# A change to a kernel

A Trainium2 kernel in raw Bass for eight cores. Each change is traced through the code before it is run; then its result is given, and at the end why.

## The inputs

From the reference program:

~~~python
kernel_name = 'mk_seq_postln_d1_jaxref_1024_1b75bf'
~~~

The reference program's inputs, by name, type and shape, before any split over the cores:

~~~text
L0_attn_x: float32 [8, 2048, 1024]
L0_attn_wq_w: float32 [1024, 1024]
L0_attn_wq_b: float32 [1024]
L0_attn_wk_w: float32 [1024, 1024]
L0_attn_wk_b: float32 [1024]
L0_attn_wv_w: float32 [1024, 1024]
L0_attn_wv_b: float32 [1024]
L0_attn_wo_w: float32 [1024, 1024]
L0_attn_wo_b: float32 [1024]
L0_ffn_wqkv: float32 [2, 1024, 1536]
L0_ffn_q_scale: float32 [2, 64]
L0_ffn_k_scale: float32 [2, 64]
L0_ffn_wo: float32 [2, 512, 1024]
L0_ffn_ln_g: float32 [2, 1024]
L0_ffn_ln_b: float32 [2, 1024]
L0_ffn_w1: float32 [2, 1024, 5460]
L0_ffn_b1: float32 [2, 5460]
L0_ffn_w2: float32 [2, 2730, 1024]
L0_ffn_b2: float32 [2, 1024]
~~~

## The kernel

This version passes the check below. Parts that the changes do not touch are left out, as marked.

~~~python
import contextlib
import collections
import itertools
import numpy as np
import ml_dtypes
import concourse.bass as bass
import concourse.mybir as mybir
from concourse.bass_utils import run_bass_kernel_spmd
F32 = mybir.dt.float32
BF16 = mybir.dt.bfloat16
AF = mybir.ActivationFunctionType
ALU = mybir.AluOpType
AX = mybir.AxisListType
BF = ml_dtypes.bfloat16
D = 1024
T = 2048
NT = T // 128
NF = D // 128
NP = 8
HD = 64
GSCALE = HD ** -0.5
LP = 4
WIN = 512
NW = T // WIN
HID = 2730
HIDP = 2816
NHC = HIDP // 128
QK_SCALE = 8.0
GOFF = 60.0
LOFF = 36.0
MASKED = -30000.0
SHUF_SWAP = [i ^ 1 for i in range(32)]
def _pair_perm():
    pp = np.empty(HD, np.int64)
    pp[0::2] = np.arange(32)
    pp[1::2] = np.arange(32) + 32
    return pp
def host_constants():
# ... lines 39 to 48 left out
    c["g_cos"] = np.tile(cos64, (2, 1)).astype(np.float32)
    c["g_sin"] = np.tile(sin64, (2, 1)).astype(np.float32)
# ... lines 51 to 57 left out
    def inter(even, odd):
        out = np.empty((64, T))
        out[0::2] = even; out[1::2] = odd
        return np.tile(out, (2, 1)).astype(np.float32)
# ... lines 62 to 70 left out
    ones2 = np.zeros((128, 128), np.float32)
# ... lines 72 to 75 left out
def prep_weights(inp):
# ... lines 77 to 79 left out
    def rows(a, k):
        m = a.shape[1]
        return np.ascontiguousarray(a.reshape(k, 128, m).transpose(1, 0, 2).reshape(128, k * m))
    def spread(v):
        return np.ascontiguousarray(np.broadcast_to(np.asarray(v).reshape(1, -1), (128, np.asarray(v).size)))
    wq = np.asarray(inp["L0_attn_wq_w"])[:, gperm]
    wk = np.asarray(inp["L0_attn_wk_w"])[:, gperm]
    wv = np.asarray(inp["L0_attn_wv_w"])
# ... lines 88 to 98 left out
    for l in range(2):
# ... lines 100 to 103 left out
        qs = np.tile(np.asarray(inp["L0_ffn_q_scale"][l])[perm], 2)
        ks = np.tile(np.asarray(inp["L0_ffn_k_scale"][l])[perm], 2)
# ... lines 106 to 118 left out
        w2p[:HID] = np.asarray(inp["L0_ffn_w2"][l])
        w[f"l{l}_w2"] = rows(w2p, NHC)
        w[f"l{l}_b2"] = spread(inp["L0_ffn_b2"][l])
    return w
class Step:
    def __init__(self):
        self.tr = self.qk = self.nk = self.mlp = self.w2 = None
        self.av, self.segs, self.done, self.ex = [], [], [], []
MM = {"V": 8, "K": 8, "Q": 8, "s": 1, "W": 8, "X": 8, "v": 8, "k": 8, "q": 8, "o": 4, "h": 8, "Y": 8}
PAIR_JOBS = [("K", 0), ("K", 1), ("s", 4), ("K", 2), ("s", 5), ("K", 3), ("s", 6), ("Q", 0), ("s", 7), ("Q", 1), ("s", 0),
             ("Q", 2), ("s", 1), ("Q", 3), ("s", 2), ("s", 3)]
LAYER_TILES = [[(4, 0, 0, 512)], [(5, 128, 0, 384), (7, 384, 384, 128)], [(6, 256, 0, 256), (1, 0, 256, 256)],
               [(3, 0, 0, 512)], [(2, 0, 0, 384), (0, 0, 384, 128)]]
def layer_units(w):
    if w > 0:
        return LAYER_TILES
    return [LAYER_TILES[0], LAYER_TILES[1], LAYER_TILES[2][:1]]
class Plan:
    def __init__(self):
        self.steps, self.jobs, self.units, self.chunks = [], [], [], []
        self.queue, self.open, self.pend = [], None, []
        self.later = collections.defaultdict(list)
        self.ended, self.banks = {}, []
        self.wide, self.turn = False, 0
        self.norms = []
        self.lns = []
        self.load()
        self.attention()
        self.layer(0)
        self.layer(1)
        self.index = {j: g for g, j in enumerate(self.jobs)}
    def bank(self, job):
        if self.wide:
            self.turn = (self.turn + 1) % 4
            return 4 + self.turn
        return 13 - max(6, self.banks[-1]) if self.banks else 6
    def now(self):
        return len(self.steps)
    def push(self, kind, l, a, b, ready=0):
        self.queue.append((ready, (kind, l, a, b)))
        self.queue.sort(key=lambda j: "ho".find(j[1][0]) % 3)
    def step(self, mm=0, qk=None, tr=None, mlp=None, w2=None, nk=None):
        s = Step()
        now = self.now()
        s.tr, s.qk, s.mlp, s.w2, s.nk = tr, qk, mlp, w2, nk
        while mm > 0:
            if self.open is None:
                i = next((i for i, (ready, _) in enumerate(self.queue) if ready <= now), None)
                if i is None or (len(s.done) > 1 and not self.wide):
                    break
                job = self.queue.pop(i)[1]
                self.open = [len(self.jobs), 0, MM[job[0]]]
                self.jobs.append(job)
                self.banks.append(self.bank(job))
            g, m0, end = self.open
            m1 = end if self.jobs[g][0] == "h" else min(end, m0 + mm)
            s.segs.append((g, m0, m1))
            mm -= 2 if self.jobs[g][0] == "h" else m1 - m0
            if m1 == end:
                s.done.append(g)
                self.open = None
            else:
                self.open[1] = m1
        if qk is not None:
            self.pend.append(qk)
        first = qk is not None and self.pend and self.units[self.pend[0]][2] and self.units[self.pend[0]][0] > 0
        while len(self.pend) > (3 if first else 2) or (qk is None and nk is None and self.pend and not s.av):
            s.av.append(self.pend.pop(0))
            first = False
        s.ex = self.later.pop(now, [])
        if self.lns and self.lns[0][0] <= now:
            _, l, t = self.lns[0]
            if t < 2 or ("h", l, t - 2, 0) in self.ended:
                self.lns.pop(0)
                s.ex.append(("L2", l + 1, t))
                self.push("h", l, t, 0, now + (3 if t < 12 else 2))
        self.steps.append(s)
        for g in s.done:
            self.ended[self.jobs[g]] = now
            self.follow(self.jobs[g], now)
        for u in s.av:
            if self.units[u][-1]:
                self.closed(self.units[u][0], now)
        return s
    def mm_left(self):
        return sum(2 if j[0] == "h" else MM[j[0]] for _, j in self.queue) + (self.open[2] - self.open[1] if self.open else 0)
    def follow(self, job, now):
        kind, l, a, b = job
        if kind == "s" and b == 3:
            self.later[now + 1].append(("G1", 0, a))
            self.later[now + 3].append(("G2", 0, a))
        elif kind == "W" and b == 1:
            self.later[now + 1].append(("L1", 0, a))
            self.later[now + 3].append(("L2", 0, a))
            self.push("X", 0, a, 0, now + 6)
        elif kind == "o" and b == 1:
            self.later[now + (4 if a < 12 else 3)].append(("L1", l + 1, a))
            self.lns.append((now + (6 if a < 12 else 5), l, a))
        elif kind in "kq":
            self.later[now + 1].append(("SQ", l, job))
            if kind == "q":
                self.norms.append((now + 2, l, a, b))
    def closed(self, n, now):
        kind, l, a, b = self.chunks[n]
        if kind == "g" and a == NP - 1:
            for t in range(4 * b, 4 * b + 4):
                for h in range(2):
                    self.push("W", 0, t, h, now + (8 if b < 3 else 4))
        elif kind == "l" and b == LP - 1 and a < NW - 1:
            for i in range(4):
                for h in range(2):
                    self.push("o", l, 4 * a + i, h, now + 3 + 4 * i)
    def load(self):
        for i in range(NT + 1):
# ... lines 233 to 242 left out
            while self.queue:
                self.step(8)
        for t in range(4):
            self.push("V", 0, t, 1)
            if t < 2:
                self.push("s", 0, 0, 7 - 4 * t)
        while self.queue:
            self.step(8)
    def attention(self):
        for p in range(NP):
            if p < 4:
                for t in range(4 * p + 4, min(4 * p + 8, NT)):
                    self.push("V", 0, t, 1)
            if p < NP - 1:
                for kind, c in PAIR_JOBS:
                    self.push(kind, 0, p + 1, c)
            total = self.mm_left()
            given = 0
            for j in range(4):
                n = len(self.chunks)
                self.chunks.append(("g", 0, p, j))
                for kt in range(NT):
                    u = len(self.units)
                    self.units.append((n, kt, kt == 0, kt == NT - 1))
                    s = 16 * j + kt
                    if p < NP - 1:
                        want = min(total, -(-total * (s + 1) // 56))
                        self.step(want - given, qk=u)
                        given = want
                    else:
                        self.step(5, qk=u)
            assert p == NP - 1 or self.mm_left() == 0, (p, self.mm_left())
        while self.pend:
            self.step(8)
    def window_jobs(self, l, w):
        for c in range(LP):
            self.push("k", l, w, c)
            self.push("q", l, w, c)
            if c > 0 and c < 3:
                self.push("v", l, w, 2 * c - 2)
                self.push("v", l, w, 2 * c - 1)
    def norm(self, mm):
        if self.norms and self.norms[0][0] <= self.now():
            _, l, w, c = self.norms.pop(0)
            u = len(self.units)
            self.units.append((None, (l, w, c), False, False))
            self.later[self.now() + 1].append(("F", l, (w, c)))
            self.ended[("n", l, w, c)] = self.now()
            self.step(mm, nk=u)
# ... lines 292 to 348 left out
    def unit_ready(self, l, w, c):
        need = ("n", l, w, c)
        if self.wide and self.open is not None or ("v", l, w, 3) not in self.ended:
            return False
        return need in self.ended and self.ended[need] + 2 < self.now()
class Sems:
    def __init__(self, nc, es):
        self.nc, self.es = nc, es
    def add(self, *names):
        for n in names:
            self.__setattr__(n, self.es.enter_context(self.nc.semaphore(n)))
class Mem:
    pass
class Count:
    def __init__(self):
        self.n = 0
    def up(self):
        self.n += 1
        return 1
def build_nc():
    nc = bass.Bass("TRN2", target_bir_lowering=False)
    X = nc.dram_tensor("x", [T, D], F32, kind="ExternalInput").ap()
    OUT = nc.dram_tensor("out", [T, D], F32, kind="ExternalOutput").ap()
    dins = {}
    def din(name, shape, dt=F32):
        dins[name] = nc.dram_tensor(name, list(shape), dt, kind="ExternalInput").ap()
# ... lines 375 to 387 left out
    spill_x2 = nc.dram_tensor("spill_x2", [T, D], F32, kind="Internal").ap()
    spill_x3 = nc.dram_tensor("spill_x3", [T, D], F32, kind="Internal").ap()
    spill_x1 = [nc.dram_tensor(f"spill_x1{l}", [T + 1, D], F32, kind="Internal").ap() for l in range(2)]
    plan = Plan()
    JOBS, INDEX, UNITS, CHUNKS, STEPS = plan.jobs, plan.index, plan.units, plan.chunks, plan.steps
    before, last, evicted, nv, ns = [], {}, [], 0, 0
    for g, job in enumerate(JOBS):
        before.append(last.get(plan.banks[g]))
        last[plan.banks[g]] = g
        if job[0] in "hY":
# ... lines 398 to 403 left out
    NU = len(UNITS)
# ... lines 405 to 413 left out
    NM = len(mlp_order[0])
    def mlp_pair(i):
        if i < 9:
            return i % 3, i - 3 if i >= 3 else None
        p = (i - 9) % 4
        if i - 9 >= 4:
            return p, i - 4
        return p, 6 + p if p < 3 else None
# ... lines 422 to 424 left out
    with es:
        KB = 1024
        base = 3
        arena = es.enter_context(nc.sbuf_tensor("ARENA", [128, (207 - base) * KB // 4], F32)).ap()
        s = Sems(nc, es)
        m = Mem()
        def at(kb, elems, dt, p0=0, pn=128):
            size = 4 if dt == F32 else 2
            e0 = int((kb - base) * KB) // size
            return arena.bitcast(dt)[p0:p0 + pn, e0:e0 + elems]
        def small(name, cols, dt=F32):
            return es.enter_context(nc.sbuf_tensor(name, [128, cols], dt)).ap()
        ident = small("ident_s", 128, BF16)
        tri = small("tri_s", 512, BF16)
        ones2 = small("ones2_s", 128, BF16)
        bqk = small("bqk_s", 4 * NP)
# ... lines 441 to 453 left out
        PS = es.enter_context(nc.psum_tensor("PS", [128, 4096], F32)).ap()
        PSB = PS.bitcast(BF16)
        def bank(b, n=1):
            return PS[:, b * 512:(b + n) * 512]
        def bank16(b):
            return PSB[:, b * 1024:(b + 1) * 1024]
# ... lines 460 to 463 left out
        m.XIN = [at(83 + 4 * i, D, F32) for i in range(4)]
# ... lines 465 to 467 left out
        m.WV = [at(131 + 8 * i, NF * 512, BF16) for i in range(2)]
        m.WO = at(131, NF * D, BF16)
        m.COS, m.SIN = at(147, T, F32), at(155, T, F32)
        m.XR = [at(147 + 4 * i, D, F32) for i in range(4)]
        m.WQK = [at(163 + 4 * i, NF * 256, BF16) for i in range(2)]
        m.XB = [at(163 + 2 * i, D, BF16) for i in range(2)]
        m.BO = at(167, D, F32)
        m.TA = [at(171 + 4 * i, 512, F32) for i in range(2)]
        m.TB = [at(173 + 4 * i, 512, F32) for i in range(2)]
        m.SQ = [at(179 + i, 512, BF16) for i in range(2)]
        m.P = [at(181 + 2 * i, D, BF16) for i in range(3)]
        m.RAB = [at(187 + 4 * i, 1024, F32) for i in range(2)]
        m.RA = [at(187 + 4 * i, 512, F32) for i in range(2)]
        m.RB = [at(189 + 4 * i, 512, F32) for i in range(2)]
        m.R = [at(195 + 2 * i, 512, F32) for i in range(2)]
        m.BV = at(199, D, F32)
        m.LQK = at(35, NF * D, BF16)
        m.LV = at(51, NF * 512, BF16)
        m.LO = at(59, 4 * D, BF16)
# ... lines 487 to 517 left out
        D_x = [s.D_x0, s.D_x1, s.D_x2, s.D_x3]
# ... lines 519 to 529 left out
        def exps(u):
            kind, l, a, b = CHUNKS[UNITS[u][0]]
            if valued[u] % 4 < 3:
                return m.P[valued[u] % 4]
            return P4[2 if kind == "l" else int(a >= 4)]
        def job_done(e, *job):
            e.wait_ge(s.T_pj, INDEX[job] + 1)
        def job_evicted(e, g):
            eng, n = evicted[g]
            if eng == "V":
                e.wait_ge(s.V_pj, n)
            else:
                e.wait_ge(s.S_pj, n)
        rope = {j: r for r, j in enumerate(j for j in JOBS if j[0] in "KQ")}
        rope_job = {r: j for j, r in rope.items()}
        def rope_index(p, idx):
            return rope[("Q", 0, p, idx) if idx < 4 else ("K", 0, p, idx - 4)]
        def lrope(l, w, r):
            return 32 * l + 8 * w + r
        def tab_ready(e, l, w):
            e.wait_ge(D_tab[w], 16 * ((2 * l + 1 + (w == 3)) if w % 2 else l + 1))
        def sums_used(e, n):
            if n < 32:
                e.wait_ge(s.P_ot, n + 1)
            else:
                e.wait_ge(s.V_ot, n - 31)
        def ln_index(stage, t):
            return 16 * stage + t
        def after_w2(e, l):
            e.wait_ge(s.T_w2, 16 * (l + 1))
        def sync_program(e):
            for i in range(2):
                e.dma_start(out=m.XIN[i], in_=X[i * 128:(i + 1) * 128, :]).then_inc(D_x[i], 16)
            e.dma_start(out=ident, in_=dins["ident"]).then_inc(s.D_c, 16)
            e.dma_start(out=tri, in_=dins["tri"]).then_inc(s.D_c, 16)
            e.dma_start(out=ones2, in_=dins["ones2"]).then_inc(s.D_c, 16)
            e.dma_start(out=bqk, in_=dins["bqk"]).then_inc(s.D_c, 16)
            for i in range(2, 4):
                e.dma_start(out=m.XIN[i], in_=X[i * 128:(i + 1) * 128, :]).then_inc(D_x[i], 16)
            e.dma_start(out=m.BV, in_=dins["bv"]).then_inc(s.D_bv, 16)
            for l in range(2):
                e.dma_start(out=sc[l], in_=dins[f"l{l}_sc"]).then_inc(s.D_sc, 16)
                e.dma_start(out=m.SR[l], in_=dins[f"l{l}_sr"]).then_inc(s.D_sc, 16)
            e.dma_start(out=m.COS, in_=dins["g_cos"]).then_inc(s.D_cs, 16)
            e.dma_start(out=m.SIN, in_=dins["g_sin"]).then_inc(s.D_cs, 16)
            for i in range(4, NT):
                e.wait_ge(s.V_xc, i - 3)
                e.dma_start(out=m.XIN[i % 4], in_=X[i * 128:(i + 1) * 128, :]).then_inc(D_x[i % 4], 16)
            for l in range(2):
                e.dma_start(out=spill_x1[l][0:1, 512:1024], in_=dins["zrow"]).then_inc(s.D_z, 16)
            e.wait_ge(s.T_av, 384)
            e.dma_start(out=m.TAB[0], in_=dins["xpos"][0]).then_inc(s.D_tab0, 16)
            job_done(e, "Q", 0, NP - 1, 3)
            e.dma_start(out=m.BO, in_=dins["bo"]).then_inc(s.D_bo, 16)
            e.wait_ge(s.V_rb, 64)
            for t in range(4):
                e.dma_start(out=m.XR[t], in_=X[t * 128:(t + 1) * 128, :]).then_inc(D_xr[t], 16)
            for t in range(NT):
                e.wait_ge(s.V_ln, ln_index(0, t) + 1)
                e.dma_start(out=spill_x2[t * 128:(t + 1) * 128, :], in_=m.XR[t % 4]).then_inc(D_st[t % 4], 16)
                if t + 4 < NT:
                    e.wait_ge(s.P_xb, t + 1)
                    e.wait_ge(D_st[t % 4], 16 * (t // 4 + 1))
                    e.dma_start(out=m.XR[t % 4], in_=X[(t + 4) * 128:(t + 5) * 128, :]).then_inc(D_xr[t % 4], 16)
            for l in range(2):
                sync_layer(e, l)
            for i in range(4):
                e.wait_ge(D_st[i], 16 * 12)
            for i in range(3):
                e.wait_ge(D_ms[i], 16 * (12 if i == 0 else 10))
        def sync_layer(e, l):
# ... lines 601 to 622 left out
            for w in range(NW):
# ... lines 624 to 626 left out
                for t in range(4 * w, 4 * w + 4):
                    e.wait_ge(s.V_pj, evicted[INDEX[("o", l, t, 1)]][1])
                    e.dma_start(out=spill_x1[l][t * 128 + 1:(t + 1) * 128 + 1, :], in_=m.XR[t % 4]).then_inc(D_st[t % 4], 16)
                    e.wait_ge(D_st[t % 4], 16 * (k0 + t // 4 + 1))
                    if t == 0:
                        e.wait_ge(s.D_z, 32)
# ... lines 633 to 646 left out
            for t in range(NT):
# ... lines 648 to 656 left out
                if t + 3 < NT:
# ... lines 658 to 660 left out
                    e.dma_start(out=m.XM[t % 3], in_=spill_x1[l][(t + 3) * 128 + 1:(t + 4) * 128 + 1, :]).then_inc(D_mx[t % 3], 16)
                if l == 1 and t + 4 < NT:
                    e.wait_ge(s.P_xr, 32 + t + 1)
                    e.dma_start(out=m.X2R[t % 4], in_=spill_x2[(t + 4) * 128:(t + 5) * 128, :]).then_inc(D_y[t % 4], 16)
        def gpsimd_program(e):
            own, sq, xr, xb = Count(), Count(), Count(), Count()
            e.dma_start(out=m.WV[0], in_=dins["wv"][0]).then_inc(s.D_wv0, 16)
            e.dma_start(out=m.WQK[0], in_=dins["wqk"][0]).then_inc(s.D_qk0, 16)
            e.memset(m.Vall[:, :, 64:128], 1.0).then_inc(s.P_one, 1)
            e.dma_start(out=m.WV[1], in_=dins["wv"][1]).then_inc(s.D_wv1, 16)
            e.dma_start(out=m.WQK[1], in_=dins["wqk"][1]).then_inc(s.D_qk1, 16)
            normed = {}
            added = {}
            mtile = [0, 0]
            w1_next = [4, 4]
            for now, st in enumerate(STEPS):
                if st.qk is not None:
                    n, i = UNITS[st.qk][:2]
                    kind, l, a, b = CHUNKS[n]
                    if kind == "g" and b == 0 and i == 3:
                        gpsimd_weights(e, a)
                    if kind == "g" and a == NP - 1 and b == 0 and i == 6:
                        for t in range(4):
                            e.wait_ge(s.D_bo, 16)
                            e.wait_ge(D_xr[t], 16)
                            e.tensor_tensor(m.XR[t], m.XR[t], m.BO, ALU.add).then_inc(s.P_xr, xr.up())
                    if kind == "l" and b == 0 and i == 0 and a < NW - 1:
                        gpsimd_fold(e, l, a + 1)
                for g in st.done:
                    kind, l, a, b = JOBS[g]
                    if kind in "KQ":
                        r = rope[JOBS[g]]
                        dst = (m.KT if kind == "K" else m.QT)[a % 2][:, b * 512:(b + 1) * 512]
                        e.wait_ge(s.V_ra, r + 1)
                        e.wait_ge(s.V_rb, r + 1)
                        e.tensor_tensor(dst, m.TA[r % 2], m.TB[r % 2], ALU.add).then_inc(s.P_kq, 1)
                        if r >= 2:
                            k0, _, p0, c0 = rope_job[r - 2]
                            job_done(e, "s", 0, p0, c0 + (4 if k0 == "K" else 0))
                        e.wait_ge(s.P_kq, r + 1)
                        e.tensor_tensor(m.SQ[r % 2], dst, dst, ALU.mult).then_inc(s.P_sq, sq.up())
                    elif kind in "kq":
                        r = lrope(l, a, 2 * b + (kind == "q"))
                        tab = m.TAB[a][:, (1536 if kind == "k" else 512):(2048 if kind == "k" else 1024)]
                        e.wait_ge(s.V_ta, r + 1)
                        job_evicted(e, g)
                        e.wait_ge(s.P_tab, 8 * l + 2 * (a + 1))
                        if r >= 4:
                            e.wait_ge(s.V_kq, r - 3)
                        e.tensor_tensor(m.TR[r % 4], m.TB[r % 2], tab, ALU.mult).then_inc(s.P_own, own.up())
                        e.wait_ge(s.P_own, own.n)
                        e.tensor_tensor(m.TR[r % 4], m.TA[r % 2], m.TR[r % 4], ALU.add).then_inc(s.P_ab, 1)
# ... lines 713 to 725 left out
                for n, h in normed.pop(now, []):
# ... lines 727 to 729 left out
                    if h == 0:
                        e.tensor_tensor(oa, m.RA[n % 2][0:64, :], m.R[n % 2][0:64, :], ALU.mult).then_inc(s.P_own, own.up())
                    else:
                        e.wait_ge(s.P_own, own.n)
                        e.wait_ge(s.P_sq, sq.n)
                        e.wait_ge(s.P_xr, xr.n)
                        e.wait_ge(s.P_xb, xb.n)
                        e.tensor_tensor(ob, m.RB[n % 2][64:128, :], m.R[n % 2][64:128, :], ALU.mult).then_inc(s.P_ot, 1)
                        e.wait_ge(s.P_ot, n + 1)
                for what, stage, t in st.ex:
                    if what == "L2" and stage == 0:
                        e.wait_ge(s.V_ln, ln_index(0, t) + 1)
                        if t >= 2:
                            job_done(e, "X", 0, t - 2, 0)
                        e.tensor_copy(m.XB[t % 2], m.XR[t % 4]).then_inc(s.P_xb, xb.up())
                        if t + 4 < NT:
                            added.setdefault(now + 3, []).append(t + 4)
                for t in added.pop(now, []):
                    e.wait_ge(D_xr[t % 4], 16 * (t // 4 + 1))
                    e.tensor_tensor(m.XR[t % 4], m.XR[t % 4], m.BO, ALU.add).then_inc(s.P_xr, xr.up())
                if st.mlp is not None:
                    l, cc, b = st.mlp
# ... lines 752 to 763 left out
                if st.w2 is not None:
# ... lines 765 to 773 left out
                    else:
                        e.tensor_tensor(m.XM[t % 3], m.XM[t % 3], m.B2, ALU.add).then_inc(s.P_own, own.up())
                        e.wait_ge(D_y[t % 4], 16 * (t // 4 + 1))
                        e.wait_ge(s.P_own, own.n)
# ... lines 778 to 783 left out
        def gpsimd_weights(e, p):
            if p + 2 < NP:
                job_done(e, "Q", 0, p, 3)
                e.dma_start(out=m.WQK[p % 2], in_=dins["wqk"][p + 2]).then_inc(D_qk[p % 2], 16)
            if p == 3:
                job_done(e, "V", 0, 15, 1)
                e.dma_start(out=m.WO, in_=dins["wo"]).then_inc(s.D_wo, 16)
            if p == 4:
                e.wait_ge(s.T_av, 256)
                e.dma_start(out=m.LQK, in_=dins["l0_wqk"]).then_inc(s.D_lw, 16)
                e.dma_start(out=m.LV, in_=dins["l0_wv"]).then_inc(s.D_lw, 16)
        def gpsimd_layer(e, l):
            if l == 0:
                job_done(e, "W", 0, 15, 1)
            else:
                after_w2(e, 0)
            gpsimd_fold(e, l, 0)
            e.memset(m.vall[:, :, 64:128], 1.0).then_inc(s.P_lone, 1)
        def gpsimd_fold(e, l, w):
            e.wait_ge(s.D_sc, 64)
            tab_ready(e, l, w)
            for k in (3, 1):
                tab = m.TAB[w][:, k * 512:(k + 1) * 512]
                e.tensor_scalar(tab, tab, sc[l][:, k:k + 1], None, ALU.mult).then_inc(s.P_tab, 1)
        def tensor_program(e):
            mtile = [0, 0]
            e.wait_ge(s.D_c, 64)
            for st in STEPS:
                if st.tr is not None:
                    i = st.tr
                    e.wait_ge(s.V_xc, i + 1)
                    if i >= 2:
                        e.wait_ge(s.S_xt, i - 1)
                    for c in range(NF):
                        k = e.transpose(bank16(i % 2)[:, c * 128:(c + 1) * 128], m.XC[i % 3][:, c * 128:(c + 1) * 128], ident)
                    k.then_inc(s.T_tr, 1)
                if st.qk is not None:
                    tensor_scores(e, st.qk)
                if st.nk is not None:
                    tensor_sums(e, st.nk)
                for g, m0, m1 in st.segs:
                    tensor_job(e, g, m0, m1)
                for u in st.av:
                    tensor_values(e, u)
                if st.mlp is not None:
                    l, cc, b = st.mlp
                    i = mtile[l]
                    mtile[l] += 1
                    tensor_hidden(e, l, i, cc, b)
                if st.w2 is not None:
                    tensor_output(e, *st.w2)
        def tensor_scores(e, u):
            n, i, first, final = UNITS[u]
            kind, l, a, b = CHUNKS[n]
            S = bank(2 * (u % 2), 2)
            if u >= 2:
                e.wait_ge(s.S_exp, u - 1)
            else:
                e.wait_ge(s.S_xt, NT)
            if kind == "g":
                if b == 0 and i == 0:
# ... lines 845 to 847 left out
                e.matmul(S[:, 512:1024], kt[64:128, i * 128:(i + 1) * 128], q[64:128, :],
                         start=True, stop=True).then_inc(s.T_qk, 1)
            else:
                if i == 0:
# ... lines 852 to 864 left out
        def masked(w, i):
            if i == 0 or (i == 2 and w == 0):
                return [(0, 0, 128)]
            if i in (1, 2):
                return [(0, 0, 128), (384, 0 if i == 1 else 256, 128)]
            return [(384, 256, 128)] if i == 3 else [(256, 256, 256)]
        def tensor_sums(e, u):
            l, w, c = UNITS[u][1]
            S = bank(2 * (u % 2), 2)
            r = lrope(l, w, 2 * c)
            e.wait_ge(s.S_exp, u - 1)
            if u in layer_u0 and l == 1:
                e.wait_ge(s.V_w2, 16)
            e.wait_ge(s.S_sq, r + 2)
            e.matmul(S[:, 0:512], ones2, m.SQL[r % 4], start=True, stop=True)
            e.matmul(S[:, 512:1024], ones2, m.SQL[r % 4 + 1], start=True, stop=True).then_inc(s.T_qk, 1)
        def tensor_values(e, u):
            n, i, first, final = UNITS[u]
            kind, l, a, b = CHUNKS[n]
            P = exps(u)
# ... lines 885 to 912 left out
        def tensor_job(e, g, m0, m1):
# ... lines 914 to 924 left out
            if kind == "V":
                if m0 == 0:
                    e.wait_ge(s.S_xt, a + 1)
                    e.wait_ge(D_wv[b], 16)
                for c in range(m0, m1):
                    k = e.matmul(out, m.XW[a // 4][:, c, (a % 4) * 128:(a % 4 + 1) * 128], m.WV[b][:, c * 512:(c + 1) * 512],
                                 start=c == 0, stop=c == 7)
            elif kind in "KQ":
                if m0 == 0:
                    e.wait_ge(s.S_xt, 4 * b + 4)
                    e.wait_ge(D_qk[a % 2], 16 * (a // 2 + 1))
                col = 128 if kind == "K" else 0
                for c in range(m0, m1):
                    k = e.matmul(out, m.WQK[a % 2][:, c * 256 + col:c * 256 + col + 128], m.XW[b][:, c, :],
                                 start=c == 0, stop=c == 7)
            elif kind == "s":
                r = rope_index(a, b)
                e.wait_ge(s.P_sq, r + 1)
                k = e.matmul(out, ones2, m.SQ[r % 2], start=True, stop=True)
            elif kind == "W":
                if m0 == 0:
                    e.wait_ge(s.P_ot, 28 + a // 4 + 1)
                    e.wait_ge(s.D_wo, 16)
                for c in range(m0, m1):
                    k = e.matmul(out, m.OT[c][:, a * 128:(a + 1) * 128], m.WO[:, c * D + b * 512:c * D + (b + 1) * 512],
                                 start=c == 0, stop=c == 7)
            elif kind in "XhY":
                if m0 == 0:
# ... lines 953 to 1021 left out
            k.then_inc(s.T_w2, 1)
        def vector_program(e):
            own = Count()
            guard = Count()
            mtile = [0, 0]
            sums, recips, outs = {}, {}, {}
            e.memset(tiny, 1e-30).then_inc(s.V_cst, 1)
            e.memset(eps, 1e-5).then_inc(s.V_cst, 1)
            for now, st in enumerate(STEPS):
                if st.tr is not None:
                    i = st.tr
                    e.wait_ge(D_x[i % 4], 16 * (i // 4 + 1))
                    if i >= 3:
                        e.wait_ge(s.T_tr, i - 2)
                    e.tensor_copy(m.XC[i % 3], m.XIN[i % 4]).then_inc(s.V_xc, 1)
                for n in outs.pop(now, []):
                    kind, l, a, b = CHUNKS[n]
                    if a >= 2:
                        job_done(e, "o", l, 4 * a - 5, 1)
                    e.wait_ge(s.S_rc, n - 31)
                    e.tensor_tensor(m.oT[a % 2][b][0:64, :], m.RA[n % 2][0:64, :], m.R[n % 2][0:64, :], ALU.mult)
                    e.tensor_tensor(m.oT[a % 2][b][64:128, :], m.RB[n % 2][64:128, :], m.R[n % 2][64:128, :],
                                    ALU.mult).then_inc(s.V_ot, 1)
                for u in (u for u in st.av if UNITS[u][3]):
                    n = UNITS[u][0]
                    e.wait_ge(s.T_av, valued[u] + 1)
                    if n >= 2:
                        sums_used(e, n - 2)
                    e.tensor_copy(m.RAB[n % 2], bank(4, 2)).then_inc(s.V_oe, 1)
                    if CHUNKS[n][0] == "l":
                        outs.setdefault(now + (1 if CHUNKS[n][2:] == (NW - 1, LP - 1) else 2), []).append(n)
# ... lines 1053 to 1072 left out
                for what, a, b in st.ex:
                    if what == "G1":
                        p = b
                        x = mx[p % 2]
                        e.wait_ge(s.V_pj, evicted[INDEX[("s", 0, p, 3)]][1])
                        e.reduce_max(mk, x[:, 4:8], axis=AX.X).then_inc(s.V_g, guard.up())
                        e.wait_ge(s.V_g, guard.n)
                        e.tensor_scalar(gprod, x[:, 0:4], mk, None, ALU.mult).then_inc(s.V_g, guard.up())
                        e.wait_ge(s.V_g, guard.n)
                        e.tensor_copy(gsw[0:64, :], gprod[64:128, :]).then_inc(s.V_g, guard.up())
                        e.tensor_copy(gsw[64:128, :], gprod[0:64, :]).then_inc(s.V_g, guard.up())
                        e.wait_ge(s.V_g, guard.n)
                        e.tensor_tensor(gc, gprod, gsw, ALU.max).then_inc(s.V_g, guard.up())
                    elif what == "G2":
                        e.wait_ge(s.S_gg, 2 * (b + 1))
                        e.tensor_scalar(gbias[b % 2], gc, -1.01 * GSCALE, GOFF, ALU.mult, ALU.add).then_inc(s.V_g, guard.up())
                    elif what == "F":
                        vector_final(e, a, *b)
# ... lines 1091 to 1094 left out
                if st.mlp is not None:
# ... lines 1096 to 1105 left out
                    e.scalar_tensor_tensor(m.H2[b][cc], bank(2 * mlp_pair(i)[0]), b1c[:, cc:cc + 1], m.GL[j % 3],
                                           ALU.add, ALU.mult).then_inc(s.V_h2, 1)
                if st.w2 is not None:
                    l, t = st.w2
                    e.wait_ge(s.T_w2, 16 * l + t + 1)
                    e.wait_ge(s.P_xr, 16 + 16 * l + t + 1)
                    e.tensor_tensor(m.XM[t % 3], bank(2 * (t % 3), 2), m.XM[t % 3], ALU.add).then_inc(s.V_w2, 1)
                    if l == 1:
                        e.wait_ge(s.V_w2, 16 + t + 1)
                        for h in range(2):
                            e.bn_stats(stats[t % 4][:, 6 * h:6 * h + 6], m.XM[t % 3][:, h * 512:(h + 1) * 512]).then_inc(s.V_own, own.up())
                    if l == 0 and t == NT - 1:
                        vector_layer(e, 1)
        def vector_layer(e, l):
            if l == 0:
                job_done(e, "Q", 0, NP - 1, 3)
            else:
                e.wait_ge(s.T_g, NM)
            e.memset(m.XW[0][:, 4:8, 0:1], 0.0).then_inc(s.V_x0, 1)
        def vector_bound(e, l, own):
            e.wait_ge(s.D_sc, 64)
            for k in range(2):
                e.reduce_max(lm[:, k:k + 1], m.SR[l][:, 64 * k:64 * k + 64], axis=AX.X,
                             apply_absolute_value=True).then_inc(s.V_own, own.up())
            e.wait_ge(s.V_own, own.n)
            e.tensor_tensor(lbias[l], lm[:, 0:1], lm[:, 1:2], ALU.mult).then_inc(s.V_own, own.up())
            e.wait_ge(s.V_own, own.n)
            e.tensor_scalar(lbias[l], lbias[l], -1.02 * QK_SCALE, LOFF, ALU.mult, ALU.add).then_inc(s.V_lb, 1)
        def vector_mean(e, stage, t, own):
            k = ln_index(stage, t)
            st = stats[t % 4]
            if stage in (1, 2):
                e.wait_ge(D_sh[t % 4], 16 * (4 * (stage - 1) + t // 4 + 1))
                e.bn_stats(st[:, 6:12], m.XR[t % 4][:, 512:1024]).then_inc(s.V_own, own.up())
            e.wait_ge(s.V_own, own.n)
            if k >= 4:
                e.wait_ge(s.V_ln, k - 3)
            e.bn_aggr(mv[t % 4], st).then_inc(s.V_mv, 1)
        def vector_norm(e, stage, t, own):
            k = ln_index(stage, t)
            e.wait_ge(s.S_rs, k + 1)
            if stage in (0, 3):
                z = m.XR[t % 4] if stage == 0 else m.XM[t % 3]
                e.scalar_tensor_tensor(nmr[t % 4], mv[t % 4][:, 0:1], -1.0, rstd[t % 4], ALU.mult, ALU.mult).then_inc(s.V_own, own.up())
                e.wait_ge(s.V_own, own.n)
                e.tensor_scalar(z, z, rstd[t % 4], nmr[t % 4], ALU.mult, ALU.add).then_inc(s.V_ln, 1)
                return
            l = stage - 1
            e.wait_ge(s.D_lc, 48 * (l + 1))
            e.wait_ge(s.V_ln, k)
            e.scalar_tensor_tensor(m.LNT, m.XR[t % 4], mv[t % 4][:, 0:1], m.LG, ALU.subtract, ALU.mult).then_inc(s.V_own, own.up())
            e.wait_ge(s.V_own, own.n)
            if t >= 2:
                job_done(e, "h", l, t - 2, 0)
            e.scalar_tensor_tensor(m.HB[t % 2], m.LNT, rstd[t % 4], m.LB, ALU.mult, ALU.add).then_inc(s.V_ln, 1)
        def vector_job(e, g, own):
            kind, l, a, b = JOBS[g]
# ... lines 1163 to 1167 left out
            if kind in "kq":
# ... lines 1169 to 1174 left out
                if r >= 2:
                    e.wait_ge(s.P_ab, r - 1)
                    e.wait_ge(s.S_sq, r - 1)
                e.scalar_tensor_tensor(m.TA[r % 2], src, sc[l][:, k:k + 1], tab, ALU.mult, ALU.mult).then_inc(s.V_ta, 1)
                e.stream_shuffle(m.TB[r % 2], src, SHUF_SWAP).then_inc(s.V_pj, 1)
                return
            if kind == "V":
                if a == 0 and b == 0:
                    e.wait_ge(s.D_bv, 16)
                for k in range(4):
                    p = 4 * b + k
# ... lines 1186 to 1189 left out
            elif kind in "KQ":
# ... lines 1191 to 1193 left out
                if r == 0:
                    e.wait_ge(s.D_cs, 32)
                if r >= 2:
                    e.wait_ge(s.P_kq, r - 1)
                e.scalar_tensor_tensor(m.TA[r % 2], src, bqk[:, b0:b0 + 1], m.COS[:, cols], ALU.add, ALU.mult).then_inc(s.V_ra, 1)
                e.stream_shuffle(m.TB[r % 2], src, SHUF_SWAP).then_inc(s.V_pj, 1)
                e.wait_ge(s.V_pj, evicted[g][1])
                e.scalar_tensor_tensor(m.TB[r % 2], m.TB[r % 2], bqk[:, b0 + 8:b0 + 9], m.SIN[:, cols],
                                       ALU.add, ALU.mult).then_inc(s.V_rb, 1)
            elif kind == "s":
                e.reduce_max(mx[a % 2][:, b:b + 1], src, axis=AX.X).then_inc(s.V_pj, 1)
            elif kind == "W":
# ... lines 1206 to 1208 left out
                e.wait_ge(s.V_pj, evicted[g][1])
                e.bn_stats(stats[a % 4][:, 6 * b:6 * b + 6], z).then_inc(s.V_own, own.up())
            elif kind == "X":
                w, i = divmod(a, 4)
# ... lines 1213 to 1228 left out
            elif kind == "o":
# ... lines 1230 to 1232 left out
                if b == 0:
                    e.wait_ge(s.V_pj, evicted[g][1])
                    e.bn_stats(stats[a % 4][:, 0:6], z).then_inc(s.V_own, own.up())
        def vector_final(e, l, w, c):
            e.wait_ge(s.S_ri, sums_of.index(sum_unit[(l, w, c)]) + 1)
            for i, dst in enumerate((m.kT[w % 3][c], m.qT[w % 2][c])):
                r = lrope(l, w, 2 * c + i)
                e.wait_ge(s.P_ab, r + 1)
                e.scalar_tensor_tensor(dst, m.RI[:, 512 * i:512 * i + 512], 1e12, m.TR[r % 4], ALU.min, ALU.mult).then_inc(s.V_kq, 1)
        def scalar_program(e):
            own = Count()
# ... lines 1244 to 1247 left out
            for st in STEPS:
# ... lines 1249 to 1253 left out
                if st.qk is not None:
# ... lines 1255 to 1259 left out
                    if kind == "g" and i == 3:
                        if CHUNKS[n] == ("g", 0, 0, 0):
                            e.wait_ge(s.S_xt, NT)
                        if CHUNKS[n] == ("g", 0, 4, 0):
                            e.wait_ge(s.V_pj, evicted[INDEX[("V", 0, NT - 1, 1)]][1])
                    if kind == "g":
                        if first:
# ... lines 1267 to 1281 left out
                if st.nk is not None:
# ... lines 1283 to 1288 left out
                    e.wait_ge(s.T_qk, u + 1)
                    e.activation(m.RI, bank(2 * (u % 2), 2), AF.Ln, bias=tiny).then_inc(s.S_exp, 1)
                    e.wait_ge(s.S_exp, u + 1)
                    e.activation(m.RI, m.RI, AF.Exp, scale=-0.5).then_inc(s.S_ri, 1)
# ... lines 1293 to 1302 left out
                for n in closed:
                    p = n % 2
                    e.wait_ge(s.V_oe, n + 1)
                    sums_used(e, n - 2)
                    e.activation(m.R[p][0:64, :], m.RA[p][64:128, :], AF.Ln).then_inc(s.S_own, own.up())
                    e.activation(m.R[p][64:128, :], m.RB[p][0:64, :], AF.Ln).then_inc(s.S_own, own.up())
                    e.wait_ge(s.S_own, own.n)
                    e.activation(m.R[p], m.R[p], AF.Exp, scale=-1.0).then_inc(s.S_rc, 1)
                closed = [UNITS[u][0] for u in st.av if UNITS[u][3] and CHUNKS[UNITS[u][0]][0] == "l"]
                for what, a, b in st.ex:
                    if what == "G1":
                        e.wait_ge(s.V_g, 6 * b + 5)
                        e.activation(gc, gc, AF.Ln, bias=tiny).then_inc(s.S_gg, gg.up())
                        e.wait_ge(s.S_gg, gg.n)
                        e.activation(gc, gc, AF.Exp, scale=0.5).then_inc(s.S_gg, gg.up())
                    elif what == "L1":
                        k = ln_index(a, b)
                        e.wait_ge(s.V_mv, k + 1)
                        e.activation(rstd[b % 4], mv[b % 4][:, 1:2], AF.Ln, bias=eps).then_inc(s.S_own, own.up())
                        e.wait_ge(s.S_own, own.n)
                        e.activation(rstd[b % 4], rstd[b % 4], AF.Exp, scale=-0.5).then_inc(s.S_rs, 1)
# ... lines 1324 to 1386 left out
~~~

## The check

Each version is built for the chip and then run in the instruction-level simulator with its race detector on. The run must end, and the outputs must be finite and agree with the reference within bounds. A version can fail by a data race, a semaphore race, a deadlock, NaN or inf, wrong values, a read of memory that it has not written, or a refusal by the build. The simulator fills memory that was never written with NaN and refuses most reads of bytes that still belong to an earlier tile.

## Change 1, to the kernel above

~~~diff
--- before.py
+++ after.py
@@ -125,8 +125,8 @@
         self.tr = self.qk = self.nk = self.mlp = self.w2 = None
         self.av, self.segs, self.done, self.ex = [], [], [], []
 MM = {"V": 8, "K": 8, "Q": 8, "s": 1, "W": 8, "X": 8, "v": 8, "k": 8, "q": 8, "o": 4, "h": 8, "Y": 8}
-PAIR_JOBS = [("K", 0), ("K", 1), ("s", 4), ("K", 2), ("s", 5), ("K", 3), ("s", 6), ("Q", 0), ("s", 7), ("Q", 1), ("s", 0),
-             ("Q", 2), ("s", 1), ("Q", 3), ("s", 2), ("s", 3)]
+PAIR_JOBS = [("K", 0), ("K", 1), ("K", 2), ("s", 4), ("K", 3), ("s", 5), ("Q", 0), ("s", 6), ("Q", 1), ("s", 7),
+             ("Q", 2), ("s", 0), ("Q", 3), ("s", 1), ("s", 2), ("s", 3)]
 LAYER_TILES = [[(4, 0, 0, 512)], [(5, 128, 0, 384), (7, 384, 384, 128)], [(6, 256, 0, 256), (1, 0, 256, 256)],
                [(3, 0, 0, 512)], [(2, 0, 0, 384), (0, 0, 384, 128)]]
 def layer_units(w):
@@ -139,6 +139,7 @@
         self.queue, self.open, self.pend = [], None, []
         self.later = collections.defaultdict(list)
         self.ended, self.banks = {}, []
+        self.left = {}
         self.wide, self.turn = False, 0
         self.norms = []
         self.lns = []
@@ -166,7 +167,10 @@
                 i = next((i for i, (ready, _) in enumerate(self.queue) if ready <= now), None)
                 if i is None or (len(s.done) > 1 and not self.wide):
                     break
-                job = self.queue.pop(i)[1]
+                job = self.queue[i][1]
+                if job[0] in "KQsV" and qk is not None and self.left.get(self.bank(job), -2) + 1 > now:
+                    break
+                self.queue.pop(i)
                 self.open = [len(self.jobs), 0, MM[job[0]]]
                 self.jobs.append(job)
                 self.banks.append(self.bank(job))
@@ -195,6 +199,7 @@
         self.steps.append(s)
         for g in s.done:
             self.ended[self.jobs[g]] = now
+            self.left[self.banks[g]] = now + (2 if self.jobs[g][0] in "KQ" else 1)
             self.follow(self.jobs[g], now)
         for u in s.av:
             if self.units[u][-1]:
@@ -266,9 +271,9 @@
                     self.units.append((n, kt, kt == 0, kt == NT - 1))
                     s = 16 * j + kt
                     if p < NP - 1:
-                        want = min(total, -(-total * (s + 1) // 56))
-                        self.step(want - given, qk=u)
-                        given = want
+                        want = min(total, -(-total * (s + 1) // 54))
+                        self.step(min(3, want - given), qk=u)
+                        given = total - self.mm_left()
                     else:
                         self.step(5, qk=u)
             assert p == NP - 1 or self.mm_left() == 0, (p, self.mm_left())
@@ -474,7 +479,7 @@
         m.BO = at(167, D, F32)
         m.TA = [at(171 + 4 * i, 512, F32) for i in range(2)]
         m.TB = [at(173 + 4 * i, 512, F32) for i in range(2)]
-        m.SQ = [at(179 + i, 512, BF16) for i in range(2)]
+        m.SQ = [at(k, 512, BF16) for k in (179, 180, 205, 206)]
         m.P = [at(181 + 2 * i, D, BF16) for i in range(3)]
         m.RAB = [at(187 + 4 * i, 1024, F32) for i in range(2)]
         m.RA = [at(187 + 4 * i, 512, F32) for i in range(2)]
@@ -558,23 +563,24 @@
         def after_w2(e, l):
             e.wait_ge(s.T_w2, 16 * (l + 1))
         def sync_program(e):
+            e.dma_start(out=ident, in_=dins["ident"]).then_inc(s.D_id, 16)
             for i in range(2):
                 e.dma_start(out=m.XIN[i], in_=X[i * 128:(i + 1) * 128, :]).then_inc(D_x[i], 16)
-            e.dma_start(out=ident, in_=dins["ident"]).then_inc(s.D_c, 16)
-            e.dma_start(out=tri, in_=dins["tri"]).then_inc(s.D_c, 16)
-            e.dma_start(out=ones2, in_=dins["ones2"]).then_inc(s.D_c, 16)
-            e.dma_start(out=bqk, in_=dins["bqk"]).then_inc(s.D_c, 16)
+            e.dma_start(out=m.BV, in_=dins["bv"]).then_inc(s.D_bv, 16)
             for i in range(2, 4):
                 e.dma_start(out=m.XIN[i], in_=X[i * 128:(i + 1) * 128, :]).then_inc(D_x[i], 16)
-            e.dma_start(out=m.BV, in_=dins["bv"]).then_inc(s.D_bv, 16)
+            for i in range(4, NT):
+                e.wait_ge(s.V_xc, i - 3)
+                e.dma_start(out=m.XIN[i % 4], in_=X[i * 128:(i + 1) * 128, :]).then_inc(D_x[i % 4], 16)
+                if i == 4:
+                    e.dma_start(out=ones2, in_=dins["ones2"]).then_inc(s.D_c, 16)
+                    e.dma_start(out=bqk, in_=dins["bqk"]).then_inc(s.D_c, 16)
+                    e.dma_start(out=tri, in_=dins["tri"]).then_inc(s.D_c, 16)
+                    e.dma_start(out=m.COS, in_=dins["g_cos"]).then_inc(s.D_cs, 16)
+                    e.dma_start(out=m.SIN, in_=dins["g_sin"]).then_inc(s.D_cs, 16)
             for l in range(2):
                 e.dma_start(out=sc[l], in_=dins[f"l{l}_sc"]).then_inc(s.D_sc, 16)
                 e.dma_start(out=m.SR[l], in_=dins[f"l{l}_sr"]).then_inc(s.D_sc, 16)
-            e.dma_start(out=m.COS, in_=dins["g_cos"]).then_inc(s.D_cs, 16)
-            e.dma_start(out=m.SIN, in_=dins["g_sin"]).then_inc(s.D_cs, 16)
-            for i in range(4, NT):
-                e.wait_ge(s.V_xc, i - 3)
-                e.dma_start(out=m.XIN[i % 4], in_=X[i * 128:(i + 1) * 128, :]).then_inc(D_x[i % 4], 16)
             for l in range(2):
                 e.dma_start(out=spill_x1[l][0:1, 512:1024], in_=dins["zrow"]).then_inc(s.D_z, 16)
             e.wait_ge(s.T_av, 384)
@@ -667,13 +673,17 @@
             e.dma_start(out=m.WV[0], in_=dins["wv"][0]).then_inc(s.D_wv0, 16)
             e.dma_start(out=m.WQK[0], in_=dins["wqk"][0]).then_inc(s.D_qk0, 16)
             e.memset(m.Vall[:, :, 64:128], 1.0).then_inc(s.P_one, 1)
-            e.dma_start(out=m.WV[1], in_=dins["wv"][1]).then_inc(s.D_wv1, 16)
-            e.dma_start(out=m.WQK[1], in_=dins["wqk"][1]).then_inc(s.D_qk1, 16)
             normed = {}
             added = {}
             mtile = [0, 0]
             w1_next = [4, 4]
             for now, st in enumerate(STEPS):
+                if st.tr == 8:
+                    e.wait_ge(D_x[0], 48)
+                    e.dma_start(out=m.WV[1], in_=dins["wv"][1]).then_inc(s.D_wv1, 16)
+                if st.tr == 12:
+                    e.wait_ge(D_x[0], 64)
+                    e.dma_start(out=m.WQK[1], in_=dins["wqk"][1]).then_inc(s.D_qk1, 16)
                 if st.qk is not None:
                     n, i = UNITS[st.qk][:2]
                     kind, l, a, b = CHUNKS[n]
@@ -694,11 +704,11 @@
                         e.wait_ge(s.V_ra, r + 1)
                         e.wait_ge(s.V_rb, r + 1)
                         e.tensor_tensor(dst, m.TA[r % 2], m.TB[r % 2], ALU.add).then_inc(s.P_kq, 1)
-                        if r >= 2:
-                            k0, _, p0, c0 = rope_job[r - 2]
+                        if r >= 4:
+                            k0, _, p0, c0 = rope_job[r - 4]
                             job_done(e, "s", 0, p0, c0 + (4 if k0 == "K" else 0))
                         e.wait_ge(s.P_kq, r + 1)
-                        e.tensor_tensor(m.SQ[r % 2], dst, dst, ALU.mult).then_inc(s.P_sq, sq.up())
+                        e.tensor_tensor(m.SQ[r % 4], dst, dst, ALU.mult).then_inc(s.P_sq, sq.up())
                     elif kind in "kq":
                         r = lrope(l, a, 2 * b + (kind == "q"))
                         tab = m.TAB[a][:, (1536 if kind == "k" else 512):(2048 if kind == "k" else 1024)]
@@ -807,7 +817,7 @@
                 e.tensor_scalar(tab, tab, sc[l][:, k:k + 1], None, ALU.mult).then_inc(s.P_tab, 1)
         def tensor_program(e):
             mtile = [0, 0]
-            e.wait_ge(s.D_c, 64)
+            e.wait_ge(s.D_id, 16)
             for st in STEPS:
                 if st.tr is not None:
                     i = st.tr
@@ -931,6 +941,8 @@
                                  start=c == 0, stop=c == 7)
             elif kind in "KQ":
                 if m0 == 0:
+                    if a == 0:
+                        e.wait_ge(s.D_c, 48)
                     e.wait_ge(s.S_xt, 4 * b + 4)
                     e.wait_ge(D_qk[a % 2], 16 * (a // 2 + 1))
                 col = 128 if kind == "K" else 0
@@ -940,7 +952,7 @@
             elif kind == "s":
                 r = rope_index(a, b)
                 e.wait_ge(s.P_sq, r + 1)
-                k = e.matmul(out, ones2, m.SQ[r % 2], start=True, stop=True)
+                k = e.matmul(out, ones2, m.SQ[r % 4], start=True, stop=True)
             elif kind == "W":
                 if m0 == 0:
                     e.wait_ge(s.P_ot, 28 + a // 4 + 1)
@@ -1028,8 +1040,7 @@
             e.memset(tiny, 1e-30).then_inc(s.V_cst, 1)
             e.memset(eps, 1e-5).then_inc(s.V_cst, 1)
             for now, st in enumerate(STEPS):
-                if st.tr is not None:
-                    i = st.tr
+                for i in ((0, 1, 2) if st.tr == 0 else () if st.tr is None or st.tr + 2 >= NT else (st.tr + 2,)):
                     e.wait_ge(D_x[i % 4], 16 * (i // 4 + 1))
                     if i >= 3:
                         e.wait_ge(s.T_tr, i - 2)
~~~

### Trace

1. Hunks in order.
 - `PAIR_JOBS`: each "s" job moves about two K/Q jobs later.
 - `Plan.left`: per-bank step number; a K/Q/s/V job is not opened while its bank is recent.
 - Job end: `self.left` is set to `now + 2` or `now + 1`.
 - `attention`: pacing over 54 steps, capped at 3, `given` recounted.
 - `m.SQ`: four 1 KiB slots at 179, 180, 205, 206.
 - `sync_program`: order of loads; `ident` moves to `D_id`; `D_c` now counts 3 loads.
 - `gpsimd_program`: `WV[1]` and `WQK[1]` loads move to the steps with `st.tr` 8 and 12; the SQ guard goes from r-2 to r-4, index mod 4.
 - `tensor_program`: waits `D_id` 16; pair-0 K/Q jobs wait `D_c` 48; "s" reads `SQ[r % 4]`.
 - `vector_program`: casts into `XC` run two tiles ahead.

2. Job order. Rope numbers follow JOBS. In a pair they are K0..K3 = 0..3 and Q0..Q3 = 4..7, under both lists. `rope_index` is derived from JOBS, so it follows. Each "s" must come after its rope job: s4 (K0) follows K2, s5 follows K3, s6 follows Q0, s7 follows Q1, s0 follows Q2, s1 and s2 follow Q3, s3 is last. G1 waits on `("s", 0, p, 3)`, still the last column written to `mx`, so all eight maxima are there when it reduces.

3. SQ slots. The gpsimd line for r >= 4 waits `job_done` of the "s" job of r-4. Could that job lie later in the tensor queue than the one gpsimd is serving? For Q0 (4): s4, earlier. Q1 (5): s5, just before Q0. Q2 (6): s6, before Q1. Q3 (7): s7, before Q2. Next K0 (8): s0, before Q3. Next K3 (11): s3, the last of the previous pair. Every one is earlier, and from gpsimd each "s" waits only for `P_sq` >= its own r+1, served earlier there. No cycle. For pair 0 the printed pushes end with s7 and s3; the middle is left out, but those jobs passed under the tighter r-2 guard, which required each "s" no later than the new guard does. The overwrite of `SQ[r % 4]` is thus after the matmul that read it. The Trainium skill's page on TensorE says matmuls start and complete in program order, so the job count is a sound release.

4. `TA`/`TB` remain two-deep. Vector waits `P_kq` >= r-1, which means the add of r-2 has completed. The square reads only `dst`, behind `P_kq` r+1. Closed.

5. SQ addresses. Slot 205 covers 205..206 KiB and slot 206 covers 206..207 KiB. The arena runs from 3 to 207, so the last byte is exactly inside: element offset (206-3)*512 = 103936, plus 512 = 104448 = 204*512. Operands stay bf16 in SBUF. Overlap: P ends at 187, `RAB` at 195, `R` at 199, `BV` at 199+4 = 203. Among printed buffers nothing reaches 205. `P4`, `SR` and some layer buffers have left-out addresses, so a neighbour there cannot be excluded on the page.

6. The planner's assertion `self.mm_left() == 0`. Could the bank hold leave work after 64 steps? Heaviest pair: 4 V jobs, 8 K/Q jobs and 8 "s" is 32+64+8 = 104. Allowance is ceil(104(s+1)/54). K1 ends at s=24, K2 at s=28 (56 done). s4 runs at 29; K3 shares K2's bank and needs now >= 28+3 = 31. It runs 3, 3, 2 at 31..33, with s5 in the spare unit of 33. Q0 runs 36..38 with s6, Q1 41..43 with s7, Q2 46..48 with s0, Q3 51..53 with s1. s2 waits for 56 on Q3's bank, s3 goes in the same step. All done at 56, below 63. For the 72 pairs the pace is slower than this five-step period; Q3 and s1 finish near 51, s2 and s3 near 54. G1 and G2 follow at +1 and +3, at most 57 and 59, before the next pair's first unit. The assertion holds.

7. `self.bank(job)` is now called once for the test and once for the append. Does the wide branch advance `turn` twice? The test is behind `job[0] in "KQsV"` and `qk is not None`; layer jobs are lower-case or other letters, so the call is not reached for them. Without wide it has no side effect. Physical bank safety does not rest on `left`: `before` is computed from the new banks, `evicted` from the new job order.

8. Vector casts. At `tr` 0: tiles 0, 1, 2 into XC 0, 1, 2. At `tr` 1: tile 3 into XC[0], waiting `T_tr` >= 1 (tile 0 transposed). At `tr` 8: tile 10, `T_tr` >= 8, so tile 7, the previous owner of XC[1], is gone. At `tr` 13: tile 15, `T_tr` >= 13. At 14 and 15 the tuple is empty. Total 3+13 = 16, in order, so `V_xc` still counts tiles. Transposing tile t-1 requires tensor work of steps up to t-1, whose evictions vector has already issued in earlier steps. The load of tile t+2 waits `V_xc` >= t-1, met. No cycle.

9. Early loads. Sync issues ones2, bqk, tri, COS and SIN after tile 4, which needs only `V_xc` >= 1. `D_c` totals 48 and pair-0 K/Q jobs wait for all 48; the first pair-0 K/Q job comes before every "s" or mask matmul in the tensor queue. Vector reads `bqk` only after the job's `T_pj`, so it inherits that order. `D_cs` 32 is waited for at r = 0. The `sc`/`SR` loads now follow tile 15, needing `V_xc` 12. Would a `D_sc` wait on vector before that block? The call of `vector_bound` is left out; nothing printed places it before the casts.

10. Gpsimd loads. `D_x[0]` is 48 when tile 8 has landed. Tile 12 is issued only at `V_xc` >= 9, after vector's own 48 wait, so no later increment can meet the wait. 64 is the final value. The Trainium skill's DMA page warns about two in-flight transfers on one semaphore; here they are serial. WV[1] serves only `("V", t, 1)` jobs, printed as pushed after the tile loop (t<4) or in attention; all 16 are accounted for. WQK[1] serves pair 1. Tensor waits `D_wv[1]` and `D_qk[1]` as before, and a blocked gpsimd does not hold tiles 8 or 12 back, since the casts depend on tensor and the rope adds of earlier steps.

11. The uses of `s.D_id` are new. The `s.add` lines are left out and no hunk touches them, so its creation cannot be shown here. `ident` is loaded first and waited for at 16 before the first transpose.

12. Weighing: no printed line gives a race, cycle or unwritten read. The riskiest new access is the write of `SQ[r % 4]` at 205/206, closed against its reader by the `job_done` on the "s" of r-4. What remains open is unseen: the neighbours at 205..207 and the creation of `D_id`. The forecast is a pass.

Verdict before the run: it passes the check (chance of passing: 77 in 100).

### Result

The version passed the check. It also gave the right result on a Trainium2 chip.

## Why change 1 passed

A near version deadlocked:

~~~text
DeadlockException: Deadlock detected!
simulate(): machine quiescent with 5 timeline(s) still parked — deadlock:
  Core 0: DVE waits for ACT, ACT waits for DVE.
  Core 0: DVE is stuck at I-16982 (EventSemaphore, just before kernel.py:1106): S_gg (Sem164) is 14 and must be >= 16. ACT I-20935 (Activation, kernel.py:1333) would add 1, but comes 4 instructions after I-20931, where ACT is stuck; 1 more instruction would add to it.
  Core 0: ACT is stuck at I-20931 (EventSemaphore, just before kernel.py:1287): V_g (Sem180) is 47 and must be >= 48. DVE I-16983 (TensorScalarPtr, kernel.py:1106) would add 1, but comes 1 instruction after I-16982, where DVE is stuck.
[cut]
~~~

From that version to this one (the hunks that bear on the fault; one other is left out):

~~~diff
--- before.py
+++ after.py
@@ -255,36 +255,29 @@
             self.step(8)
     def attention(self):
-        for p in range(NP - 2):
+        for p in range(NP):
             if p < 4:
                 for t in range(4 * p + 4, min(4 * p + 8, NT)):
                     self.push("V", 0, t, 1)
-            for kind, c in PAIR_JOBS:
-                self.push(kind, 0, p + 1, c)
-            self.pairs([(p, j) for j in range(4)], 54, 3)
-        for kind, c in PAIR_JOBS:
-            self.push(kind, 0, NP - 1, c)
-        self.pairs([(6, 0), (6, 1)], 28, 4)
-        for p, j in ((7, 0), (7, 1), (6, 2), (7, 2), (6, 3), (7, 3)):
-            n = len(self.chunks)
-            self.chunks.append(("g", 0, p, j))
-            for kt in range(NT):
-                u = len(self.units)
-                self.units.append((n, kt, kt == 0, kt == NT - 1))
-                self.step(3, qk=u)
+            if p < NP - 1:
+                for kind, c in PAIR_JOBS:
+                    self.push(kind, 0, p + 1, c)
+            total = self.mm_left()
+            given = 0
+            for j in range(4):
+                n = len(self.chunks)
+                self.chunks.append(("g", 0, p, j))
+                for kt in range(NT):
+                    u = len(self.units)
+                    self.units.append((n, kt, kt == 0, kt == NT - 1))
+                    s = 16 * j + kt
+                    if p < NP - 1:
+                        want = min(total, -(-total * (s + 1) // 54))
+                        self.step(min(3, want - given), qk=u)
+                        given = total - self.mm_left()
+                    else:
+                        self.step(5, qk=u)
+            assert p == NP - 1 or self.mm_left() == 0, (p, self.mm_left())
         while self.pend:
             self.step(8)
-    def pairs(self, chunks, steps, most):
-        total = self.mm_left()
-        given = 0
-        for s, ((p, j), kt) in enumerate(itertools.product(chunks, range(NT))):
-            if kt == 0:
-                n = len(self.chunks)
-                self.chunks.append(("g", 0, p, j))
-            u = len(self.units)
-            self.units.append((n, kt, kt == 0, kt == NT - 1))
-            want = min(total, -(-total * (s + 1) // steps))
-            self.step(min(most, want - given), qk=u)
-            given = total - self.mm_left()
-        assert self.mm_left() == 0, (chunks, self.mm_left())
     def window_jobs(self, l, w):
         for c in range(LP):
~~~

The margin that decides here is the one before a new pair. A pair's last "s" job queues `("G1", 0, a)` one step later and `("G2", 0, a)` three steps later. ACT must run G1's Ln and Exp before it reaches the next pair's first scores, because those need the `gbias` that DVE writes in G2, and G2 waits `e.wait_ge(s.S_gg, 2 * (b + 1))`. Within a step, the printed ACT program handles `st.qk` before `st.ex`.

In the passing version each pair has 64 steps. The bank hold `self.left` ends the heaviest pair's jobs at local step 56, so G1 falls at 57 and G2 at 59.

The near version gave pair 7 only `self.pairs([(6, 0), (6, 1)], 28, 4)`, which is 32 steps. Replayed under the `step` rules of the passing version, s3 ends at step 31. Its assertion holds, but G1 lands at 32, the step of pair 7's first unit.

The message agrees. `V_g` is 47 = 7·6+5, so G1 ran on DVE, and DVE waits for `S_gg` 16 = 2·8. ACT waits for `V_g` 48, and its next `S_gg` increment is four instructions behind. ACT's 48 wait is in left-out lines, but its place can be found. The message's lines 1106 and 1333 are G2's write and G1's Ln, each 18 lines further down than in the first kernel, so 1287 falls within the left-out lines 1267 to 1281, which follow `if first:` in the `st.qk` block. The 48th increment of `V_g` is G2's write of `gbias` for pair 7. The rule comes from the code and the message: each queue is served in order, and two queues waiting on each other never proceed.

The trace in hindsight. The forecast was right. Step 6 decided it, with the jobs "All done at 56" and G1, G2 "at most 57 and 59". It did not say that ACT's place for G1 is the deadline, and step 12 ranked the SQ slots above it. The 56 and the 54 for the 72-unit pairs both recount.

One count in step 1 is false: it says that each "s" job moves about two K/Q jobs later. By the two lists, s4 to s7, s0 and s1 each move one K/Q job later, and s2 and s3 do not move. Step 2 gives the new order correctly, so nothing later rests on that count. 

Step 3 (pair 0's middle order), step 5 (neighbours at 205 to 207), step 9 (`vector_bound` call, pair-0 order) and step 11 (`D_id` creation) rested on left-out lines. The pass settles that `D_id` exists, and that no overlap or cycle there fails in the simulator; the chip result was right too.

To carry over. When jobs are re-paced in a static plan, find the step of the last job's follow-up on each engine and check that it precedes the first consumer in that engine's order. An assertion that the job queue is empty leaves that follow-up uncovered.
